# Shorter per-iteration step schedule: fewer trailing steps and a moved tail point for the attention division

A Trainium2 kernel in raw Bass, reviewed for correctness before it was run.

## The reference

~~~python
import numpy as np
import jax
import jax.numpy as jnp
def _softmax(x, axis=-1):
    return jax.nn.softmax(x, axis=axis)
def _gelu(x):
    return jax.nn.gelu(x, approximate=True)
def _silu(x):
    return jax.nn.silu(x)
def _sigmoid(x):
    return jax.nn.sigmoid(x)
def _layernorm(x, axis=-1, eps=1e-05):
    m = jnp.mean(x, axis=axis, keepdims=True)
    v = jnp.var(x, axis=axis, keepdims=True)
    return (x - m) / jnp.sqrt(v + eps)
def _scatter_add(tgt, idx, src, axis=0):
    return tgt.at[idx].add(src)
def _segment_sum(src, seg, n):
    return jax.ops.segment_sum(src, seg, n)
kernel_name = 'mk_seq_preln_d1_jaxref_r4_818c5d'
def setup_inputs(seed: int=0):
    np.random.seed(seed)
    _w = jnp.asarray
    def _L0_attn_setup():
        import jax, jax.numpy as jnp
        import numpy as np
        import math
        H = 16
        N_EMBD = 256
        EPS = 1e-05
        key = jax.random.key(seed)
        ks = jax.random.split(key, 6)
        B, T, C = (2, 512, 256)
        x = jax.random.normal(ks[0], (B, T, C), dtype=jnp.float32)
        s = 0.02
        Wq = jax.random.normal(ks[1], (C, N_EMBD), dtype=jnp.float32) * s
        Wk = jax.random.normal(ks[2], (C, N_EMBD), dtype=jnp.float32) * s
        Wv = jax.random.normal(ks[3], (C, N_EMBD), dtype=jnp.float32) * s
        Wo = jax.random.normal(ks[4], (N_EMBD, C), dtype=jnp.float32) * s
        return {'x': x, 'Wq': Wq, 'bq': jnp.zeros((N_EMBD,), jnp.float32), 'Wk': Wk, 'bk': jnp.zeros((N_EMBD,), jnp.float32), 'Wv': Wv, 'bv': jnp.zeros((N_EMBD,), jnp.float32), 'Wo': Wo, 'bo': jnp.zeros((C,), jnp.float32), 'gamma': jnp.ones((C,), jnp.float32), 'beta': jnp.zeros((C,), jnp.float32)}
    _L0_attn_in = _L0_attn_setup()
    def _L0_ffn_setup():
        import jax, jax.numpy as jnp
        import numpy as np
        import math
        D_IN = 256
        FEATURES = (1024, 1024, 256)
        BATCH, SEQ = (8, 512)
        def _conn_dense(kernel_bool, x):
            w = jnp.where(kernel_bool, jnp.float32(1.0), jnp.float32(-1.0))
            return x @ w
        key = jax.random.key(seed)
        kx, kk0, kk1, kk2 = jax.random.split(key, 4)
        x = jax.random.normal(kx, (BATCH, SEQ, D_IN), dtype=jnp.float32)
        k0 = jax.random.randint(kk0, (2 * D_IN, FEATURES[0]), 0, 2).astype(jnp.bool_)
        k1 = jax.random.randint(kk1, (FEATURES[0], FEATURES[1]), 0, 2).astype(jnp.bool_)
        k2 = jax.random.randint(kk2, (FEATURES[1], FEATURES[2]), 0, 2).astype(jnp.bool_)
        s0 = jnp.asarray(1.0 / math.sqrt(2 * D_IN), dtype=jnp.float32)
        s1 = jnp.asarray(1.0 / math.sqrt(FEATURES[0]), dtype=jnp.float32)
        s2 = jnp.asarray(1.0 / math.sqrt(FEATURES[1]), dtype=jnp.float32)
        return {'x': x, 'k0': k0, 'k1': k1, 'k2': k2, 's0': s0, 's1': s1, 's2': s2}
    _L0_ffn_in = _L0_ffn_setup()
    _d = {'L0_attn_x': _L0_attn_in['x'], 'L0_attn_Wq': _L0_attn_in['Wq'], 'L0_attn_bq': _L0_attn_in['bq'], 'L0_attn_Wk': _L0_attn_in['Wk'], 'L0_attn_bk': _L0_attn_in['bk'], 'L0_attn_Wv': _L0_attn_in['Wv'], 'L0_attn_bv': _L0_attn_in['bv'], 'L0_attn_Wo': _L0_attn_in['Wo'], 'L0_attn_bo': _L0_attn_in['bo'], 'L0_attn_gamma': _L0_attn_in['gamma'], 'L0_attn_beta': _L0_attn_in['beta'], 'L0_ffn_k0': _L0_ffn_in['k0'], 'L0_ffn_k1': _L0_ffn_in['k1'], 'L0_ffn_k2': _L0_ffn_in['k2'], 'L0_ffn_s0': _L0_ffn_in['s0'], 'L0_ffn_s1': _L0_ffn_in['s1'], 'L0_ffn_s2': _L0_ffn_in['s2']}
    _x0 = _d['L0_attn_x']
    _d['L0_attn_x'] = jax.random.normal(jax.random.fold_in(jax.random.key(seed), 1), (16, 512, 256), dtype=_x0.dtype)
    del _x0
    return _d
def reference(L0_attn_x, L0_attn_Wq, L0_attn_bq, L0_attn_Wk, L0_attn_bk, L0_attn_Wv, L0_attn_bv, L0_attn_Wo, L0_attn_bo, L0_attn_gamma, L0_attn_beta, L0_ffn_k0, L0_ffn_k1, L0_ffn_k2, L0_ffn_s0, L0_ffn_s1, L0_ffn_s2):
    def _L0_attn_ref(x, Wq, bq, Wk, bk, Wv, bv, Wo, bo, gamma, beta):
        import jax, jax.numpy as jnp
        import numpy as np
        import math
        H = 16
        N_EMBD = 256
        EPS = 1e-05
        B, T, _ = x.shape
        Dh = N_EMBD // H
        def split_heads(y):
            return y.reshape(B, T, H, Dh).transpose(0, 2, 1, 3)
        q = split_heads(x @ Wq + bq)
        k = split_heads(x @ Wk + bk)
        v = split_heads(x @ Wv + bv)
        att = jnp.einsum('bhtd,bhsd->bhts', q, k) * (1.0 / math.sqrt(Dh))
        causal = jnp.tril(jnp.ones((T, T), dtype=bool))
        att = jnp.where(causal[None, None], att, -jnp.inf)
        att = jax.nn.softmax(att, axis=-1)
        o = jnp.einsum('bhts,bhsd->bhtd', att, v)
        o = o.transpose(0, 2, 1, 3).reshape(B, T, N_EMBD)
        y = o @ Wo + bo
        mu = jnp.mean(y, axis=-1, keepdims=True)
        var = jnp.var(y, axis=-1, keepdims=True)
        return (y - mu) * jax.lax.rsqrt(var + EPS) * gamma + beta
    def _L0_ffn_ref(x, k0, k1, k2, s0, s1, s2):
        import jax, jax.numpy as jnp
        import numpy as np
        import math
        D_IN = 256
        FEATURES = (1024, 1024, 256)
        BATCH, SEQ = (8, 512)
        def _conn_dense(kernel_bool, x):
            w = jnp.where(kernel_bool, jnp.float32(1.0), jnp.float32(-1.0))
            return x @ w
        h = jnp.concatenate([x, -x], axis=-1)
        h = s0 * _conn_dense(k0, h)
        h = jax.nn.relu(h) * 2
        h = s1 * _conn_dense(k1, h)
        h = jax.nn.relu(h) * 2
        h = s2 * _conn_dense(k2, h)
        return h
    x = L0_attn_x
    x = x + _L0_attn_ref(_layernorm(x, axis=-1), L0_attn_Wq, L0_attn_bq, L0_attn_Wk, L0_attn_bk, L0_attn_Wv, L0_attn_bv, L0_attn_Wo, L0_attn_bo, L0_attn_gamma, L0_attn_beta)
    x = x + _L0_ffn_ref(_layernorm(x, axis=-1), L0_ffn_k0, L0_ffn_k1, L0_ffn_k2, L0_ffn_s0, L0_ffn_s1, L0_ffn_s2)
    return x
_drawn_inputs = setup_inputs
def setup_inputs(seed=0):
    import zlib
    import numpy as np
    out = dict(_drawn_inputs(seed))
    spreads = {'L0_attn_bq': (0.0, 0.8),
     'L0_attn_bk': (0.0, 0.8),
     'L0_attn_bv': (0.0, 0.1),
     'L0_attn_bo': (0.0, 0.1),
     'L0_attn_gamma': (1.0, 0.2),
     'L0_attn_beta': (0.0, 0.1)}
    factors = {'L0_attn_Wq': 6.756, 'L0_attn_Wk': 6.378}
    for name, (base, spread) in spreads.items():
        noise = np.random.default_rng([zlib.crc32(name.encode()), seed]).standard_normal(out[name].shape)
        drawn = base * np.exp(spread * noise) if base else spread * noise
        out[name] = jnp.asarray(drawn.astype(out[name].dtype))
    for name, factor in factors.items():
        out[name] = (out[name] * factor).astype(out[name].dtype)
    return out
~~~

## The kernel before

This version passed the check below.

Parts that the change does not touch are left out, as marked.

~~~python
import concourse.bass as bass
from concourse import mybir
from contextlib import ExitStack
P = 128
def layer_kernel(nc, x, Wq, bq, Wk, bk, Wv, bv, Wo, bo, gamma, beta, k0, k1, k2, s0, s1, s2, out):
    f32, bf16, f16, u8 = mybir.dt.float32, mybir.dt.bfloat16, mybir.dt.float16, mybir.dt.uint8
    ALU, ACT, AX = mybir.AluOpType, mybir.ActivationFunctionType, mybir.AxisListType
    B, T, C = x.shape
    H = 16
    D = C // H
    F = k1.shape[0]
    EPS = 1e-5
    NT = T // P
    KC = C // P
    KF = F // P
    HT = H // KC
    SLOT_Q = (0, 0, 1, 1, 0, 2)
    SLOT_K = (0, 1, 0, 1, 2, 0)
    ROWS_QK = 16 * len(SLOT_Q)
    ROWS_SHIFT = ROWS_QK + 3
    QB = ((3,), (2, 0), (1,))
    NU = H * len(QB)
    NS = (H // 2) * NT
    NG = H // 4
    NC_USES = 2 + 2 * KF + 2
    H2_SCALE = 1.0 / 16.0
    W_TOP = 1024.0
    WS_ALL, WS_SCALE, WS_BACK, WS_EXP = 3, 9, 12, 15
    LOOP0, LOOP1 = 3, 15
    xv = x.rearrange("b (n p) c -> b p n c", p=P)
    ov = out.rearrange("b (n p) c -> b p n c", p=P)
    ctx = ExitStack()
    with ctx:
        def place(h):
            return (h % HT) * KC + h // HT
        def sb(name, shape, dt):
            return ctx.enter_context(nc.sbuf_tensor(name, shape, dt))
        def sem(name):
            return ctx.enter_context(nc.semaphore(name))
        ident = sb("ident", [P, P], f32)
        identh = sb("identh", [P, P], bf16)
        causal = sb("causal", [P, T], bf16)
        wqk = [sb(f"wqk{n}", [P, 4, KC, P], f16) for n in ("h", "l")]
        wv = [sb(f"wv{n}", [P, KC, C], f16) for n in ("h", "l")]
        ws = sb("ws", [P, 16], f32)
        wo = sb("wo", [P, KC, C], f32)
        bqk = sb("bqk", [P, 4], f32)
        rows = sb("rows", [P, 4, C], f32)
        bv_r, bo_r, gamma_r, beta_r = (rows[:, n, :] for n in range(4))
        w0 = sb("w0", [P, KC, F], f16)
        w1 = sb("w1", [P, KF, F], f16)
        w2 = sb("w2", [P, KF, C], f16)
        sc = sb("sc", [P, 16], f32)
        neghalf = sb("neghalf", [P, NT], f32)
        x_in = sb("x_in", [P, NT, C], f32)
        resid = [sb(f"resid{n}", [P, T], f32) for n in range(2)]
        qS = [sb(f"qS{n}", [P, H, T], bf16) for n in range(2)]
        kS = [sb(f"kS{n}", [P, H, T], bf16) for n in range(2)]
        vv = [sb(f"vv{n}", [P, NT, H, D, 2], f32) for n in range(2)]
        rowmax = sb("rowmax", [P, NT, H], f32)
        negr = sb("negr", [P, NT, H], f32)
        mparts = sb("mparts", [P, NT, 3 * H], bf16)
        mT = sb("mT", [2 * 3 * H, NT // 2, P], bf16)
        probs = [sb(f"probs{n}", [P, 4, T], f32) for n in range(2)]
        osum = [sb(f"osum{n}", [P, T], f32) for n in range(2)]
        asum = sb("asum", [P, 2, KC, T], f32)
        att, sums = asum[:, 0], asum[:, 1]
        y = sb("y", [P, NT, C], f32)
        x1 = [sb(f"x1_{n}", [P, NT, C], f32) for n in range(2)]
        zT = [sb(f"zT{n}", [P, KC, T], f16) for n in ("h", "l")]
        h1 = [sb(f"h1{n}", [P, KF, T], f16) for n in ("h", "l")]
        h2 = [sb(f"h2{n}", [P, KF, T], f16) for n in ("h", "l")]
        xnT = [h1[0][:, KC * n:KC * (n + 1), :] for n in range(2)]
        halves = [h[:, :, :].bitcast(bf16).rearrange("p (n t) c -> p n t c", t=KC) for h in h1]
        parts = [[halves[1][:, 0], halves[1][:, 1], halves[1][:, 2]],
                 [halves[1][:, 3], halves[0][:, 2], halves[0][:, 3]]]
        k1_raw = h2[0][:, :, :].rearrange("p a t -> p (a t)").bitcast(u8)[:, 0:KF * F].rearrange("p (k f) -> p k f", k=KF)
        h2l_raw = h2[1][:, :, :].rearrange("p a t -> p (a t)").bitcast(u8)
        k0_raw = h2l_raw[:, 0:2 * KC * F].rearrange("p (k f) -> p k f", k=2 * KC)
        k2_raw = h2l_raw[:, 2 * KC * F:2 * KC * F + KF * C].rearrange("p (k c) -> p k c", k=KF)
        wq_raw = att[:, :, 0:C]
        wk_raw = sums[:, :, 0:C]
        wv_raw = zT[0][:, :, :].rearrange("p k t -> p (k t)").bitcast(f32).rearrange("p (k n) -> p k n", k=KC)
        psA = ctx.enter_context(nc.psum_tensor("psA", [P, 2, T], f32))
        psB = ctx.enter_context(nc.psum_tensor("psB", [P, 2, T], f32))
        psV = ctx.enter_context(nc.psum_tensor("psV", [P, T], f32))
        psC = ctx.enter_context(nc.psum_tensor("psC", [P, 3, T], f32))
        s_wraw = sem("wq_wk_wv_loaded")
        s_wmax = sem("weight_maxima_ready")
        s_wmT = sem("weight_maxima_in_psum")
        s_wst = sem("weight_scale_steps")
        s_wscl = sem("weight_scales_ready")
        s_wh = sem("weights_high_ready")
        s_bias = sem("biases_scaled")
        s_wts = sem("weights_loaded")
        s_kraw = sem("ffn_bits_loaded")
        s_ones = sem("ones_under_k")
        s_scl = sem("scalars_loaded")
        s_zero = sem("pool_cleared")
        s_const = sem("constants_ready")
        s_wqk = sem("wqk_ready")
        s_sgn = sem("signs_ready")
        s_sgs = sem("signs_steps")
        s_w0d = sem("w0_difference")
        s_wffn = sem("ffn_weights_ready")
        s_x = sem("x_loaded")
        s_xT = sem("xT_in_psum")
        s_xh = sem("xnT_high_ready")
        s_xnT = sem("xnT_ready")
        s_qk = sem("qk_in_psum")
        s_hi = sem("qk_high_ready")
        s_r1 = sem("qk_rest_ready")
        s_mid = sem("qk_mid_ready")
        s_lo = sem("qk_low_ready")
        s_stack = [sem(f"stacked_{w}") for w in "qk"]
        s_vps = sem("v_in_psum")
        s_v = sem("v_ready")
        s_s = sem("scores_in_psum")
        s_max = sem("max_taken")
        s_seen = sem("waits_apart")
        s_mstep = sem("max_part_steps")
        s_mparts = sem("max_parts_ready")
        s_mTps = sem("maxT_in_psum")
        s_mT = sem("maxT_ready")
        s_shift = sem("shift_rows_loaded")
        s_st = sem("scoresT_in_psum")
        s_exp = sem("exp_done")
        s_tri = sem("probs_masked")
        s_pv = sem("pv_done")
        s_o = sem("pv_copied")
        s_pack = [sem(f"packed{n}") for n in range(2)]
        s_rec = sem("sums_inverted")
        s_att = sem("attention_divided")
        s_res = sem("residual_loaded")
        s_xb = sem("residual_plus_beta")
        s_wo = sem("wo_in_psum")
        s_y = sem("y_ready")
        s_yg = sem("y_times_gamma")
        s_x1 = sem("x1_ready")
        s_c = sem("ffn_in_psum")
        s_ch = sem("ffn_high_ready")
        s_cl = sem("ffn_bank_read")
        s_out = sem("out_stored")
        class Norm:
            def __init__(self, tag):
                self.stats = sb(f"stats_{tag}", [P, NT, 6], f32)
                self.mv = sb(f"mv_{tag}", [P, NT, 2], f32)
                self.ve = sb(f"ve_{tag}", [P, NT], f32)
                self.rstd = sb(f"rstd_{tag}", [P, NT], f32)
                self.s_stats, self.s_mv, self.s_ve, self.s_rstd, self.s_out = (
                    sem(f"{tag}_{w}") for w in ("stats", "mean_var", "var_eps", "rstd", "normed"))
        ln1, lny, ln2 = Norm("ln1"), Norm("lny"), Norm("ln2")
        block = ctx.enter_context(nc.Block())
        def past(row, first=0):
            return not isinstance(row, int) or row > first
        def run(eng, iteration):
            for i in range(LOOP0):
                iteration(i, i % 2)
            with eng.Fori(LOOP0, LOOP1 - 1, 2) as i:
                iteration(i, LOOP0 % 2, True)
                iteration(i + 1, (LOOP0 + 1) % 2, True)
            for i in range(LOOP1, B + 3):
                iteration(i, i % 2)
        def stages(i, looped):
            def row(n):
                return n if looped or 0 <= n < B else None
            return row(i), row(i - 1), row(i - 2), row(i - 3), row(i + 1)
        SUB, FFN_START, S_START, EXTRA = 4, 4, 5, 2
        STEPS = SUB * (NS + EXTRA)
        S_END = SUB * NS
        PV_LAST, DIVIDE_LAST = SUB * NS + 1, STEPS - 3
        PIECES = KF * KC + KF * KF
        def spread(step, total, first, last):
            def upto(n):
                return min(total, max(0, -(-(n - first) * total // (last - first))))
            return range(upto(step), upto(step + 1))
        def s_units(step):
            return spread(step, NU, SUB * S_START, S_END)
        def ffn_pieces(step):
            return spread(step, PIECES, SUB * FFN_START, STEPS - SUB)
        def ffn_done(step):
            ends = [KC * (m + 1) - 1 for m in range(KF)] + [KC * KF + KF * (m + 1) - 1 for m in range(KF)]
            return [2 + ends.index(n) for n in ffn_pieces(step) if n in ends]
        def s_banks(c):
            own = [psA[:, n, :] for n in range(2)]
            return own if c is not None else own + [psC[:, n, :] for n in range(3)]
        def c_bank(u):
            return psC[:, 2 if u == NC_USES - 1 else u % 3, :]
        @block.sync
        def _(sp):
            sp.dma_start(x_in[:, :, :], xv[0]).then_inc(s_x, 16)
            sp.dma_start(wq_raw, Wq.rearrange("(k p) n -> p k n", p=P)).then_inc(s_wraw, 16)
            sp.dma_start(wk_raw, Wk.rearrange("(k p) n -> p k n", p=P)).then_inc(s_wraw, 16)
            sp.dma_start(wv_raw, Wv.rearrange("(k p) n -> p k n", p=P)).then_inc(s_wraw, 16)
            for n, s in enumerate((s0, s1, s2)):
                sp.dma_start(sc[:, n:n + 1], s.partition_broadcast(P)).then_inc(s_scl, 16)
            with nc.allow_non_contiguous_dma(reason="biases to partitions in (d, head) order"):
                for j in range(4):
                    b = (bq, bk)[j // 2]
                    src = b[(j % 2) * P:(j % 2 + 1) * P].rearrange("(h d o) -> d h o", d=D, o=1)
                    sp.dma_start(bqk[:, j:j + 1], src).then_inc(s_wts, 16)
            for n, r in enumerate((bv, bo, gamma, beta)):
                sp.dma_start(rows[:, n, :], r.partition_broadcast(P)).then_inc(s_wts, 16)
            sp.dma_start(wo[:, :, :], Wo.rearrange("(k p) n -> p k n", p=P)).then_inc(s_wts, 16)
            sp.dma_start(k0_raw, k0.rearrange("(k p) f -> p k f", p=P)).then_inc(s_kraw, 16)
            sp.dma_start(k1_raw, k1.rearrange("(k p) f -> p k f", p=P)).then_inc(s_kraw, 16)
            sp.dma_start(k2_raw, k2.rearrange("(k p) c -> p k c", p=P)).then_inc(s_kraw, 16)
            def stack(a, par, kind):
                dst, slots = (qS, kS)[kind][par], (SLOT_Q, SLOT_K)[kind]
                for part in range(3):
                    sp.wait_ge((s_hi, s_mid, s_lo)[part], 4 * a + 2 * kind + 2)
                    for n in range(len(slots)):
                        if slots[n] == part:
                            sp.dma_start(dst[16 * n:16 * n + 16, :, :],
                                         parts[kind][part]).then_inc(s_stack[kind], 16)
            def pack(b, g):
                sp.wait_ge(s_o, NG * b + g + 1)
                r = (g % 2) * 64
                sp.dma_start(asum[r:r + 64, :, g // 2, :], osum[g % 2][:, :]).then_inc(s_pack[g % 2], 16)
            def store(c, par, n):
                sp.wait_ge(s_cl, NC_USES * c + NC_USES - 1 + n)
                sp.dma_start(ov[c][:, 2 * n:2 * n + 2, :], x1[par][:, 2 * n:2 * n + 2, :]).then_inc(s_out, 16)
            def iteration(i, par, looped=False):
                a, b, c, cr, an = stages(i, looped)
                if b is not None:
                    sp.wait_ge(s_mT, b + 1)
                    dst = qS[1 - par][ROWS_QK:ROWS_SHIFT, :, :].rearrange("r h (n e q) -> r e h n q", e=2, q=P)
                    for e in range(2):
                        sp.dma_start(dst[:, e], mT[3 * H * e:3 * H * (e + 1), :, :]).then_inc(s_shift, 16)
                if a is not None:
                    stack(a, par, 0)
                    stack(a, par, 1)
                if cr is not None:
                    store(cr, 1 - par, 0)
                    store(cr, 1 - par, 1)
                if b is not None:
                    if past(b, 1):
                        sp.wait_ge(s_out, 32 * (b - 1))
                    sp.dma_start(x1[1 - par][:, :, :], xv[b]).then_inc(s_res, 16)
                if an is not None:
                    sp.wait_ge(s_xT, 2 * an)
                    sp.dma_start(x_in[:, :, :], xv[an]).then_inc(s_x, 16)
                if b is not None:
                    for g in range(NG):
                        pack(b, g)
            run(sp, iteration)
            sp.wait_ge(s_out, 32 * B)
        @block.gpsimd
        def _(pool):
            pool.memset(ident[:, :], 0.0)
            pool.memset(identh[:, :], 0.0)
            pool.memset(causal[:, :], 0.0)
            pool.memset(neghalf[:, :], -0.5).then_inc(s_zero, 1)
            pool.wait_ge(s_zero, 1)
            for m in (ident, identh):
                pool.affine_select(out=m[:, :], in_=m[:, :], compare_op=ALU.not_equal, fill=1.0, base=0,
                                   pattern=[[-1, P]], channel_multiplier=1)
            diag = causal[:, T - P:T]
            pool.affine_select(out=diag, in_=diag, compare_op=ALU.is_ge, fill=-3.0e38, base=0,
                               pattern=[[-1, P]], channel_multiplier=1).then_inc(s_const, 1)
            def rstd(ln, row):
                pool.wait_ge(ln.s_ve, row + 1)
                pool.tensor_tensor(ln.rstd[:, :], ln.ve[:, :], neghalf[:, :], ALU.pow).then_inc(ln.s_rstd, 1)
            rstd(ln1, 0)
            pool.wait_ge(ln1.s_rstd, 1)
            for n in range(2):
                pool.memset(kS[n][ROWS_QK:ROWS_SHIFT, :, :], 1.0).then_inc(s_ones, 1)
                pool.wait_ge(s_ones, n + 1)
            def ffn_weights():
                pool.wait_ge(s_kraw, 16 * 3)
                pool.wait_ge(s_sgn, 1)
                for k in range(KF):
                    pool.tensor_scalar(w1[:, k, :], k1_raw[:, k, :], sc[:, 5:6], sc[:, 6:7], ALU.mult, ALU.add)
                pool.tensor_scalar(w2[:, :, :], k2_raw, 2.0, -1.0, ALU.mult, ALU.add).then_inc(s_wffn, 1)
            def qk_low(a, j):
                mid, low = (part[:, j % 2, :] for part in parts[j // 2][1:3])
                pool.wait_ge(s_mid, 4 * a + j + 1)
                pool.tensor_tensor(low, resid[j % 2][:, :], mid, ALU.subtract).then_inc(s_lo, 1)
            def triangle(b, s):
                j, pr = s // 2, s % 2
                pool.wait_ge(s_exp, NS * b + s + 1)
                pool.sem_inc(s_seen, 1)
                p = probs[j % 2][:, 2 * pr:2 * pr + 2, 0:P]
                pool.affine_select(out=p, in_=p, compare_op=ALU.is_ge, fill=0.0, base=0,
                                   pattern=[[0, 2], [1, P]], channel_multiplier=-1).then_inc(s_tri, 1)
            def iteration(i, par, looped=False):
                a, b, c, cr, an = stages(i, looped)
                if a is not None:
                    qk_low(a, 0)
                if c is not None:
                    rstd(lny, c)
                if a is not None:
                    qk_low(a, 1)
                for s in range(NS):
                    if s == 2 and c is not None:
                        rstd(ln2, c)
                    if s == 2 and a is not None:
                        qk_low(a, 2)
                    if s == 4 and a is not None:
                        qk_low(a, 3)
                    if s == 4 and not looped and i == 0:
                        ffn_weights()
                    if b is not None:
                        triangle(b, s)
                    if b is not None and s == 20:
                        pool.wait_ge(s_res, 16 * (b + 1))
                        pool.tensor_tensor(x1[1 - par][:, :, :], x1[1 - par][:, :, :],
                                           beta_r[:, None, :].to_broadcast([P, NT, C]), ALU.add).then_inc(s_xb, 1)
                    if s == 16 and an is not None:
                        rstd(ln1, an)
            run(pool, iteration)
        @block.scalar
        def _(act):
            def x_high(a):
                for k in range(KC):
                    act.wait_ge(s_xT, 2 * a + k + 1)
                    act.activation(xnT[0][:, k, :], psA[:, k, :], ACT.Copy).then_inc(s_xh, 1)
            x_high(0)
            act.wait_ge(s_wscl, 1)
            for j in range(4):
                raw, m = (wq_raw, wk_raw)[j // 2], WS_SCALE + j // 2
                for k in range(KC):
                    act.activation(wqk[0][:, j, k, :].rearrange("p (d h) -> p d h", h=HT),
                                   raw[:, k, (j % 2) * P:(j % 2 + 1) * P].rearrange("p (h d) -> p d h", d=D),
                                   ACT.Copy, scale=ws[:, m:m + 1])
            act.activation(wv[0][:, :, :], wv_raw, ACT.Copy,
                           scale=ws[:, WS_SCALE + 2:WS_SCALE + 3]).then_inc(s_wh, 1)
            act.wait_ge(s_bias, 1)
            def qk_high(a, j):
                act.wait_ge(s_qk, 4 * a + j + 1)
                if past(a):
                    act.wait_ge(s_stack[j // 2], 96 * a)
                act.activation(parts[j // 2][0][:, j % 2, :], psA[:, j % 2, :], ACT.Identity,
                               bias=bqk[:, j:j + 1]).then_inc(s_hi, 1)
            def ffn_high(c, u):
                act.wait_ge(s_c, NC_USES * c + u + 1)
                if u < 2:
                    act.activation(zT[0][:, u, :], c_bank(u), ACT.Copy).then_inc(s_ch, 1)
                else:
                    h = (h1 if u < 2 + KF else h2)[0]
                    act.activation(h[:, (u - 2) % KF, :], c_bank(u), ACT.Relu).then_inc(s_ch, 1)
            def exp(b, s):
                g, kb, pr = s // 8, (s % 8) // 2, s % 2
                j, n = s // 2, T - P * kb
                act.wait_ge(s_st, NS * b + s + 1)
                if past(b) or j > 1:
                    act.wait_ge(s_pv, (NS // 2) * b + j - 1)
                act.activation(probs[j % 2][:, 2 * pr:2 * pr + 2, 0:n], psB[:, :, 0:n], ACT.Exp,
                               scale=ws[:, WS_EXP:WS_EXP + 1]).then_inc(s_exp, 1)
            def pv_copy(b, g):
                act.wait_ge(s_pv, (NS // 2) * b + 4 * g + 4)
                if past(b) or g > 1:
                    act.wait_ge(s_pack[g % 2], 16 * (2 * b + g // 2))
                act.activation(osum[g % 2][:, :], psV[:, :], ACT.Copy).then_inc(s_o, 1)
            def iteration(i, par, looped=False):
                a, b, c, cr, an = stages(i, looped)
                if a is not None:
                    qk_high(a, 0)
                if b is not None:
                    act.wait_ge(s_mTps, b + 1)
                    if past(b):
                        act.wait_ge(s_shift, 32 * b)
                    act.activation(mT[:, :, :].rearrange("r n q -> r (n q)"),
                                   psV[0:2 * 3 * H, :].bitcast(bf16)[:, 0:T // 2], ACT.Copy).then_inc(s_mT, 1)
                if a is not None:
                    qk_high(a, 1)
                for step in range(STEPS):
                    s = step // SUB
                    if b is not None and step == PV_LAST + 1:
                        pv_copy(b, NG - 1)
                    if b is not None and step % SUB == 0 and s < NS:
                        exp(b, s)
                        if s % 8 == 2 and s > 8:
                            pv_copy(b, s // 8 - 1)
                    if a is not None and step in (0, SUB):
                        qk_high(a, 2 + s)
                    if c is not None:
                        if step == SUB * FFN_START - SUB:
                            ffn_high(c, 0)
                            ffn_high(c, 1)
# ... lines 381 to 389 left out
        def _(dve):
# ... lines 391 to 547 left out
            def iteration(i, par, looped=False):
# ... lines 549 to 592 left out
                if not looped and i == 1:
                    w0_difference()
                for step in range(STEPS):
                    s = step // SUB
                    if a is not None:
                        for u in s_units(step):
                            unit_max(a, s_banks(c), u)
                    if c is not None:
                        for u in ffn_done(step - 2):
                            ffn_low(c, u)
                    if an is not None and step == SUB * 14:
                        dve.wait_ge(s_x, 16 * (an + 1))
                        norm_stats(ln1, an, x_in)
                    if an is not None and step == SUB * 18:
                        norm_apply(ln1, an, x_in, x_in)
                    if b is not None and step in range(SUB * 24, SUB * 28, SUB):
                        invert(b, 0, s - 24)
                    if b is not None and step == SUB * 28:
                        divide(b, 0)
                    if a is not None and step == S_END + 1:
                        max_parts(a)
                    if b is not None and step in (DIVIDE_LAST, DIVIDE_LAST + 2):
                        n = step - DIVIDE_LAST
                        invert(b, 1, n)
                        invert(b, 1, n + 1)
# ... lines 618 to 622 left out
        def _(pe):
            pe.wait_ge(s_const, 1)
            PAIRS = ((0, 0), (1, 0), (0, 1))
# ... lines 626 to 676 left out
            def scores_t(b, par, s):
# ... lines 678 to 682 left out
                if past(b) or s > 0:
                    pe.wait_ge(s_exp, NS * b + s)
                if s == 0 and past(b):
                    pe.wait_ge(s_y, 2 * b)
# ... lines 687 to 691 left out
            def pv(b, par, j):
                g, kb = j // NT, j % NT
                pe.wait_ge(s_tri, NS * b + 2 * j + 2)
                if kb == 0:
                    if g > 0:
# ... lines 697 to 703 left out
            def project(c, half):
                pe.wait_ge(s_att, 3 * c + 2 + half)
                pe.wait_ge(s_exp, NS * (c + 1))
                for n in (2 * half, 2 * half + 1):
                    for t in range(KC):
# ... lines 709 to 752 left out
            def iteration(i, par, looped=False):
# ... lines 754 to 768 left out
                if a is not None:
                    qk(a, 1)
                for step in range(STEPS):
                    s = step // SUB
                    if b is not None and step % SUB == 0 and s < NS:
                        scores_t(b, 1 - par, s)
                    if cr is not None and step % SUB == 0 and s < 4:
                        ffn3(cr, 1, s)
                    if a is not None and step in (0, SUB):
                        qk(a, 2 + s)
                    if b is not None and step == PV_LAST:
                        pv(b, 1 - par, NS // 2 - 1)
                    if b is not None and step % (2 * SUB) == SUB + 2 and 3 <= s < NS:
                        pv(b, 1 - par, (s - 3) // 2)
                    if a is not None and step == SUB * FFN_START - SUB:
                        v(a, 0)
                    if c is not None and step == SUB * FFN_START - SUB + 1:
                        if not looped and c == 0:
                            pe.wait_ge(s_wffn, 2)
                        z_transposed(c)
                    if a is not None and step == SUB * FFN_START - 1:
                        v(a, 1)
                    if a is not None:
# ... lines 792 to 802 left out
_INS = ["L0_attn_x", "L0_attn_Wq", "L0_attn_bq", "L0_attn_Wk", "L0_attn_bk", "L0_attn_Wv", "L0_attn_bv",
        "L0_attn_Wo", "L0_attn_bo", "L0_attn_gamma", "L0_attn_beta", "L0_ffn_k0", "L0_ffn_k1", "L0_ffn_k2",
        "L0_ffn_s0", "L0_ffn_s1", "L0_ffn_s2"]
def kernel(**inputs):
# ... lines 807 to 811 left out
    for name in _INS:
# ... lines 813 to 815 left out
        args.append(nc.dram_tensor(f"in_{name}", a.shape, mybir.dt.from_np(a.dtype), kind="ExternalInput").ap())
    shape = tuple(inputs["L0_attn_x"].shape)
    args.append(nc.dram_tensor("out_0", shape, mybir.dt.float32, kind="ExternalOutput").ap())
# ... lines 819 to 822 left out
~~~

## The change

Each pipeline iteration ran 34 groups of four steps, two of them after the last score group. The change cuts that tail to one group, so an iteration has 132 steps instead of 136, and the FFN pieces are spread to end at step 128 together with the score units. The last softmax-sum inversions are placed relative to the new end of the iteration, after the final PV product at step 129 and its copy at step 130. The aim is less idle time between consecutive rows.

~~~diff
--- before.py
+++ after.py
@@ -164,12 +164,12 @@
         def stages(i, looped):
             def row(n):
                 return n if looped or 0 <= n < B else None
             return row(i), row(i - 1), row(i - 2), row(i - 3), row(i + 1)
-        SUB, FFN_START, S_START, EXTRA = 4, 4, 5, 2
+        SUB, FFN_START, S_START, EXTRA = 4, 4, 5, 1
         STEPS = SUB * (NS + EXTRA)
         S_END = SUB * NS
-        PV_LAST, DIVIDE_LAST = SUB * NS + 1, STEPS - 3
+        PV_LAST, DIVIDE_LAST = SUB * NS + 1, STEPS - 1
         PIECES = KF * KC + KF * KF
         def spread(step, total, first, last):
             def upto(n):
                 return min(total, max(0, -(-(n - first) * total // (last - first))))
~~~

## The check

The check is the build for the chip, then a run in the instruction-level simulator with its race detector on. The run must end, and the outputs must be finite and agree with the reference within bounds. The ways it can end:

A. it passes
B. a data race: two accesses to the same memory (SBUF, PSUM or DRAM) that nothing orders, a PSUM bank conflict among them
C. a semaphore race: a wait that different increments can meet, or an increment or clear that is not ordered with a wait and can change what the wait sees
D. deadlock or hang: instructions wait on each other for ever, whether the build finds the cycle, the simulator stops, or the run times out
E. NaN or inf turns up in an output or on the way
F. wrong values: finite, but they differ from the reference by more than the check allows
G. a read of memory that was never written or still holds another tile's data, or an access out of bounds
H. the build refuses the kernel: no space, an operand or instruction that the hardware rules do not allow, or a check of the builder such as low-precision accumulation
I. the chip stops the program with an error

## The review, before the run

**Constants.** T is 512 and H is 16, so `NT` = 4, `NS` = 8·4 = 32, `SUB` = 4 and `S_END` = 128.
- Before: `STEPS` = 136 and `DIVIDE_LAST` = 133.
- After: `STEPS` = 132 and `DIVIDE_LAST` = 131.
- `PV_LAST` stays at 129.

The ACT, DVE and PE loops are `for step in range(STEPS)`, so the last step is now 131.

**Tail events against the new bound.**
- PE `pv(b, 1 - par, NS // 2 - 1)` at step 129 is still emitted.
- ACT `pv_copy(b, NG - 1)` at step 130 is still emitted, so `s_o` and both `s_pack` semaphores keep their totals.
- DVE `max_parts(a)` at `S_END + 1` = 129 is still emitted.
- DVE `step in (DIVIDE_LAST, DIVIDE_LAST + 2)` means steps 131 and 133. Step 131 runs `invert(b, 1, 0)` and `invert(b, 1, 1)`. Step 133 lies outside `range(132)`, so `invert(b, 1, 2)` and `invert(b, 1, 3)` are never emitted for any row. In the old version the pair was 133 and 135, and 135 was exactly the last step.

**What the lost calls signal.** Half 0 of a row still gets four inversions, at steps 96, 100, 104 and 108, and then `divide(b, 0)` at 112. Half 1 now gets two instead of four.

The bodies of `invert` and `divide` are not shown. `s_rec` is named "sums_inverted" and `s_att` "attention_divided". The Trainium skill's VectorE page says that consecutive DVE instructions do not make a read after write safe without a semaphore. A version that passed the race detector therefore likely has the division wait on `s_rec`. If each inversion increments once, row 0 reaches 6 where the full division needs 8. If only the last piece increments, the increment is missing altogether. DVE then waits on a count that only its own missing instructions could supply.

**If the second half of the division sits inside the same `if`.** In that case it vanishes too, and `s_att` gains two per row instead of three. PE's `pe.wait_ge(s_att, 3 * c + 2 + half)` asks for 3 at c = 0, half = 1. The next `s_att` increment would be `divide(1, 0)` at step 112 of iteration 2. DVE should first need the projected rows of c = 0 for `y` and its norm, and PE is stuck before producing them. Both readings stop around the end of iteration 1 or the start of iteration 2, so no output is stored.

**Could it be wrong values instead?** That needs a division that reads uninverted sums without a counting wait. Such a wait would have been too weak in the old version as well, so this is unlikely.

**Checked and found safe.**
- FFN pieces: 8·2 + 8·8 = 80, spread over steps 16 to 128. The last piece falls at step 127. `ffn_done(step - 2)` is reached at 129, so all `ffn_low` calls survive.
- FFN banks: `c_bank` still rotates by use number, and `ffn_high` and `ffn_low` wait by use count, so the denser spacing does not change the ordering.
- Score units: `spread(step, NU, 20, 128)` does not depend on `EXTRA`, and all 48 units are emitted.
- Pool: its loop is over `range(NS)` and is untouched.
- SP: packs, stacks and stores do not use `STEPS`.
- SBUF and PSUM allocation, shapes and dtypes are unchanged, so there is no new reason for the build to refuse.
- Numerics are unchanged for everything still emitted.

**Least trusted place:** the DVE test `step in (DIVIDE_LAST, DIVIDE_LAST + 2)` against `STEPS = SUB * (NS + EXTRA)`. The second member now lies past the end of the loop. Nothing else shown performs the remaining two inversions. The unshown lines did not need to, because the old schedule emitted all four.

Chances: A 2%, B 2%, C 1%, D 91%, E 1%, F 2%, G 1%, H 0%, I 0%.

Forecast: D.

## The result

The version deadlocked.

~~~text
DeadlockException: Deadlock detected!
simulate(): machine quiescent with 12 timeline(s) still parked — deadlock:
  core 0 I-127: parked on SemWait { wait: SyncWait { sync_type: semaphore, id: 123, ant_name: Some("qk_high_ready"), wait_mode: sem_ge_imm, wait_value: Some(10), wait_reg: None }, receive_overhead_ns: 0 }
  core 0 I-1416: parked on SemWait { wait: SyncWait { sync_type: semaphore, id: 122, ant_name: Some("qk_in_psum"), wait_mode: sem_ge_imm, wait_value: Some(10), wait_reg: None }, receive_overhead_ns: 4 }
  core 0 I-3134: parked on SemWait { wait: SyncWait { sync_type: semaphore, id: 150, ant_name: Some("wo_in_psum"), wait_mode: sem_ge_imm, wait_value: Some(2), wait_reg: None }, receive_overhead_ns: 7 }
  core 0 I-3136: parked on DeviceAcquire { device: Engine { engine: DVE, component: WAIT_STAGE }, role: OTHER, parts: DeviceParts { mask: 65535, mode: 0 } }
  core 0 I-3137: parked on DeviceAcquire { device: Engine { engine: DVE, component: WAIT_STAGE }, role: OTHER, parts: DeviceParts { mask: 65535, mode: 0 } }
  core 0 I-3138: parked on DeviceAcquire { device: Engine { engine: DVE, component: WAIT_STAGE }, role: OTHER, parts: DeviceParts { mask: 65535, mode: 0 } }
  core 0 I-3139: parked on DeviceAcquire { device: Engine { engine: DVE, component: WAIT_STAGE }, role: OTHER, parts: DeviceParts { mask: 65535, mode: 0 } }
  core 0 I-3141: parked on DeviceAcquire { device: Engine { engine: DVE, component: WAIT_STAGE }, role: OTHER, parts: DeviceParts { mask: 65535, mode: 0 } }
  core 0 I-540: parked on SemWait { wait: SyncWait { sync_type: semaphore, id: 165, ant_name: Some("lny_var_eps"), wait_mode: sem_ge_imm, wait_value: Some(1), wait_reg: None }, receive_overhead_ns: 35 }
  core 0 I-542: parked on DeviceAcquire { device: Engine { engine: Pool, component: WAIT_STAGE }, role: OTHER, parts: DeviceParts { mask: 65535, mode: 0 } }
  core 0 I-544: parked on DeviceAcquire { device: Engine { engine: Pool, component: WAIT_STAGE }, role: OTHER, parts: DeviceParts { mask: 65535, mode: 0 } }
  core 0 I-5527: parked on SemWait { wait: SyncWait { sync_type: semaphore, id: 147, ant_name: Some("attention_divided"), wait_mode: sem_ge_imm, wait_value: Some(3), wait_reg: None }, receive_overhead_ns: 12 }
  Core 0: DVE waits for PE, PE waits for DVE.
  The program has branches, so an instruction said to be still to come may never run.
[cut]
~~~

## The repair

A later version passed the same check. Against the failing version:

~~~diff
--- before.py
+++ after.py
@@ -159,22 +159,22 @@
             with eng.Fori(LOOP0, LOOP1 - 1, 2) as i:
                 iteration(i, LOOP0 % 2, True)
                 iteration(i + 1, (LOOP0 + 1) % 2, True)
             for i in range(LOOP1, B + 3):
                 iteration(i, i % 2)
         def stages(i, looped):
             def row(n):
                 return n if looped or 0 <= n < B else None
             return row(i), row(i - 1), row(i - 2), row(i - 3), row(i + 1)
-        SUB, FFN_START, S_START, EXTRA = 4, 4, 5, 1
+        SUB, FFN_START, S_START, EXTRA = 4, 4, 6, 2
         STEPS = SUB * (NS + EXTRA)
         S_END = SUB * NS
-        PV_LAST, DIVIDE_LAST = SUB * NS + 1, STEPS - 1
+        PV_LAST, DIVIDE_LAST = SUB * NS + 1, STEPS - 3
         PIECES = KF * KC + KF * KF
         def spread(step, total, first, last):
             def upto(n):
                 return min(total, max(0, -(-(n - first) * total // (last - first))))
             return range(upto(step), upto(step + 1))
         def s_units(step):
             return spread(step, NU, SUB * S_START, S_END)
         def ffn_pieces(step):
             return spread(step, PIECES, SUB * FFN_START, STEPS - SUB)
~~~

## Why

**The fault.** `STEPS = SUB * (NS + EXTRA)` fell from 136 to 132, because `EXTRA` went from 2 to 1 and `NS` is 32. At the same time `DIVIDE_LAST` became `STEPS - 1`, which is 131. The Vector engine's loop `for step in range(STEPS)` ends at step 131, but the tail of the attention division is tested with `step in (DIVIDE_LAST, DIVIDE_LAST + 2)`, that is 131 and 133. Step 133 does not exist, so half of that tail is never emitted for any row. In the old version the two steps were 133 and 135, and 135 was the last step.

**What was lost.** The shown part of the branch loses `invert(b, 1, 2)` and `invert(b, 1, 3)`. The lines after it (618 to 622) are left out. TensorE's `pe.wait_ge(s_att, 3 * c + 2 + half)` shows that each row is to post `s_att` three times. `divide(b, 0)` at step 112 is the only shown division. If it posts once, two more posts belong to the tail, which fits one for each of its two steps. That the third was posted in the lost step is inferred from the message.

**Where the engines stood.** The parked values all fit iteration 2, with a = 2, b = 1, c = 0.
- ScalarE waits for `qk_in_psum` at 10, which is 4·2 + 1 + 1, in `qk_high(2, 1)`.
- SP waits for `qk_high_ready` at 10, which is 4·2 + 0 + 2, in `stack(2, ..., 0)`.
- Pool waits for `lny_var_eps` at 1, in `rstd(lny, 0)`.
- TensorE waits for `attention_divided` at 3, which is 3·0 + 2 + 1, in `project(0, 1)`. `qk_in_psum` has not reached 10, so TensorE has not completed `qk(a, 1)`, which stands just before the step loop.
- The Vector engine waits for `wo_in_psum` at 2. Five more of its instructions wait for its `WAIT_STAGE`.

**The cycle in code order.** The Vector engine should have posted the third `s_att` late in iteration 1, at the tail's second step. It did not, and went on to iteration 2. There its wait on `wo_in_psum` comes before its next post of `s_att`, `divide(1, 0)` at step 112. On TensorE the wait on `s_att` at the head of `project(0, 1)` comes before that half's matmuls. So TensorE waits for the Vector engine's missing post, and the Vector engine waits for the projection that TensorE has not issued. The tool says the same: `DVE waits for PE, PE waits for DVE.` SP waits on ScalarE, ScalarE on TensorE, and Pool on the Vector engine.

**The repair.** `DIVIDE_LAST = STEPS - 3` keeps both tail steps inside the loop, and `EXTRA` back at 2 makes them 133 and 135, after `PV_LAST` at 129 and the copy at 130. The lost work is emitted again, so this cures the fault. Restoring `EXTRA` alone would give 135 and 137 and lose the second step again. Keeping `EXTRA` at 1 with `STEPS - 3` would give 129 and 131, both emitted but the first before the copy's step; not run.

`S_START` going from 5 to 6 starts the score units at step 24 instead of 20 and so spreads them over 104 steps instead of 108. All 48 are still emitted, and it has nothing to do with this fault.

**Not settled.** The bodies of `invert` and `divide` and the lines that post `s_att` and `s_wo` are left out, so the exact instruction that is missing is not shown.

## On a chip

It would hang on a chip too, because row 0's third post is absent from the Vector engine's program and its next post stands behind a wait on TensorE; the execute would be expected to end in a timeout (not run there). This rests on the code and on the Trainium skill's page Debugging Trainium Hangs, which names an unsatisfiable set of semaphore waits as a cause of kernel hangs.

## The review in hindsight

The forecast was right. The deciding step was setting the two tail steps against the loop bound: "Step 133 lies outside `range(132)`". Its second reading, that `s_att` gains two per row instead of three and TensorE stops at 3 for c = 0, half = 1, agrees with what the tool reported.

Its first reading was not what happened. It assumed one division for the whole second half, waiting on `s_rec`: "row 0 reaches 6 where the full division needs 8". The Vector engine is parked on `wo_in_psum`, not on the inversions. The wait `3 * c + 2 + half` already showed three posts per row, and with one from `divide(b, 0)` the other two pair naturally with the two members of the tuple. That would have favoured the second reading before any run.

A harmless slip: the last FFN piece falls at step 126, not 127. `upto(126)` is the ceiling of 110·80/112, which is 79, and `upto(127)` is already 80. The matching `ffn_done` is then reached at step 128, still inside the loop.

## What to carry to other kernels

When a schedule's length or a tail constant changes, list every step that a membership test such as `step in (X, X + 2)` names and set each against the new range. Work that falls past the end of a Python loop vanishes without an error, together with the semaphore posts it carried. Count the posts that each consumer's wait formula expects per trip and check that the producer still emits all of them.
